# A change to a kernel

A Trainium2 kernel in raw Bass. Each change is traced through the code before it is run; then its result is given, and at the end why.

## The inputs

The reference program's inputs, by name, type and shape:

~~~text
x: float32 [3125, 256]
src: int32 [53125]
dst: int32 [53125]
edge_type_200: int32 [53125]
edge_weight: float32 [53125]
L0_gnn_Ws: float32 [4, 256, 64]
L0_gnn_bs: float32 [4, 64]
L0_gnn_aw: float32 [4, 129]
L0_gnn_ab: float32 [4]
L0_ffn_gate_w: float32 [256, 16]
L0_ffn_gate_b: float32 [16]
L0_ffn_w1: float32 [16, 256, 512]
L0_ffn_w2: float32 [16, 256, 512]
L0_ffn_w3: float32 [16, 512, 256]
L1_gnn_rel_emb: float32 [200, 256]
L1_gnn_weight_neighbor: float32 [256, 256]
L1_gnn_a: float32 [768, 1]
L1_gnn_W3: float32 [768, 768]
L1_gnn_loop_weight: float32 [256, 256]
L1_gnn_evolve_loop_weight: float32 [256, 256]
L1_ffn_attention_mask: float32 [8, 1, 1, 256]
L1_ffn_wr: float32 [256, 1]
L1_ffn_br: float32 [1]
L1_ffn_w1: float32 [256, 1024]
L1_ffn_b1: float32 [1024]
L1_ffn_w2: float32 [1024, 256]
L1_ffn_b2: float32 [256]
~~~

## The kernel

This version passes the check below. Parts that the changes do not touch are left out, as marked.

~~~python
from contextlib import ExitStack
import numpy as np
import concourse.bass as bass
from concourse import mybir
F32 = mybir.dt.float32
F32R = mybir.dt.float32r
BF16 = mybir.dt.bfloat16
I32 = mybir.dt.int32
U16 = mybir.dt.uint16
U8 = mybir.dt.uint8
ALU = mybir.AluOpType
ACT = mybir.ActivationFunctionType
AXX = mybir.AxisListType.X
N = 3125
E = 53125
D = 256
NT = 25
NP = NT * 128
NL = N - 24 * 128
EC = 416
ET = 440
# ... lines 22 to 24 left out
DUMP = N + 128
PADID = 60000.0
NX = 16
MT = 64
MT0 = 58
KK = 1561
WEX = 3072
GW = 458
UT = 13
FH = 1024
ROWB = 5 * 128
# ... lines 36 to 59 left out
    at, off = {}, 0
# ... lines 61 to 64 left out
CONST, CONST_AT = constants()
SP, POOL = "sp", "pool"
# ... lines 67 to 76 left out
        self.sem = sem
        self.items = []
        self.swap = None
        self.linked = False
    def __call__(self, op, *args, after=(), sem=None, inc=1, **kw):
        sem = sem or self.sem
        after = [a for a in after if a is not None]
# ... lines 84 to 89 left out
    def dma(self, out, in_, sem, *after, **kw):
        return self(self.eng.dma_start, out, in_, after=after, sem=sem, inc=16, **kw)
    def own(self, fn, *after):
        self.items.append((fn, (), {}, [a for a in after if a is not None], None, 0))
    def last(self):
        return (self.sem, self.sem.n)
    def emit(self, items=None, seen=None):
        seen = {} if seen is None else seen
        for op, args, kw, after, sem, inc in self.items if items is None else items:
# ... lines 99 to 109 left out
    def step(s):
        for k in range(len(stages) - 1, -1, -1):
            if 0 <= s - k < n:
                stages[k](s - k)
    return [lambda s=s: step(s) for s in range(n + len(stages) - 1)]
def build(nc, A, out, upto=99):
    ctx = ExitStack()
    with ctx:
        nsem = [0]
        def sb(name, shape, dt=F32, cx=ctx):
            nsem[0] += 1
            return cx.enter_context(nc.sbuf_tensor(f"{name}_{nsem[0]}", shape, dt))
        def ps(name, shape, cx, dt=F32):
            nsem[0] += 1
            return cx.enter_context(nc.psum_tensor(f"{name}_{nsem[0]}", shape, dt))
        def sem(name="s"):
            nsem[0] += 1
            return Sem(ctx.enter_context(nc.semaphore(f"{name}{nsem[0]}")))
        free = {SP: [], POOL: []}
        def sems(n, cx, kind=SP):
            got = [free[kind].pop() if free[kind] else sem() for _ in range(n)]
            cx.callback(free[kind].extend, got)
            return got
# ... lines 133 to 135 left out
        vec, act, pe, pool, sp = nc.vector, nc.scalar, nc.tensor, nc.gpsimd, nc.sync
        V, S, T, P, Y = (Queue(e, sem(k)) for e, k in ((vec, "v"), (act, "s"), (pe, "t"), (pool, "p"), (sp, "y")))
        everyone = (V, S, T, P, Y)
        def act_copy(out_, in_, *after, **kw):
            return S(act.activation, out_, in_, ACT.Copy, after=after, **kw)
# ... lines 141 to 143 left out
        def conditional(flag, ready, body):
            own = {}
            def swap(s):
                if id(s) not in own:
                    own[id(s)] = (sem("c"), s)
                return own[id(s)][0]
            kept = [(q.items, q.sem) for q in everyone]
# ... lines 151 to 153 left out
            done = barrier() + [(new, new.n) for new, _ in own.values()]
# ... lines 155 to 166 left out
        cst = sb("cst", [128, CONST.shape[1]])
        def C(name, rows=128, cols=None):
            o, w = CONST_AT[name]
            return cst[0:rows, o:o + (cols or w)]
        ident = C("ident")
        iota = C("iota")
        xs = sb("xs", [128, NT, D])
        mcol = sb("mcol", [128, 4, ET])
        maskc = sb("maskc", [128, ET])
# ... lines 176 to 183 left out
        rows_d = dram("rows_d", [512, ROWB], U8)
        rec_d = dram("rec_d", [EP, 4])
        acc_d = dram("acc_d", [4 * DUMP, 260])
        tn_d = dram("tn_d", [NP, D])
        y_d = dram("y_d", [2 * NP, D])
        tab_d = dram("tab_d", [NP, 257])
        lm_d = dram("lm_d", [NP, 512])
        LCH = [(5 * i, 5 * i + 5) for i in range(5)]
        def norm_stats(j, after, st):
            st["st", j] = V(vec.bn_stats, bst[:, j, :], xs[:, j, :], after=after)
        def norm_aggr(j, st):
            st["ag", j] = V(vec.bn_aggr, mv[:, j, :], bst[:, j, :], after=[st["st", j]])
            for a, b in LCH:
                if j == b - 1:
                    t = V(vec.tensor_scalar, rstd[:, a:b], mv[:, a:b, 1], 1e-5, None, ALU.add, after=[st["ag", j]])
                    st["sq", a] = S(act.activation, rstd[:, a:b], rstd[:, a:b], ACT.Sqrt, after=[t])
        def norm_scale(j, st):
            for a, b in LCH:
                if j == b - 1:
                    t = V(vec.reciprocal, rstd[:, a:b], rstd[:, a:b], after=[st["sq", a]])
                    t = V(vec.scalar_tensor_tensor, nmr[:, a:b], mv[:, a:b, 0], -1.0, rstd[:, a:b], ALU.mult, ALU.mult, after=[t])
                    for i in range(a, b):
                        st["ln", i] = t
# ... lines 207 to 219 stand in the diff
                def run():
# ... lines 221 to 228 left out
            def dve():
                n = [0]
                def step(i):
# ... lines 232 to 238 stand in the diff
                    step(vec.tensor_copy(pre[:, 0, 256:], bm[:]))
# ... lines 240 to 242 left out
                        c = 1 - c
# ... lines 244 to 259 stand in the diff
                    pool.indirect_dma_start(rec_d, bass.IndirectOffsetOnAxis(ap=posi[:, c:c + 1], axis=0), rec[:, c, :], None).then_inc(xs_.h, 16)
                pool.wait_ge(xs_.h, 16 * EC)
# ... lines 262 to 264 left out
        def prologue(front):
# ... lines 266 to 324 stand in the diff
                          A["L0_gnn_Ws"][:, 128 * k:128 * k + 128, :].rearrange("h p o -> p h o"), s1)
# ... lines 326 to 336 stand in the diff
                    bi_["n", j] = normalize(xn[:, j % 3], j, st, bi_.get(("tr", j - 3)))
                def t_transpose(j):
# ... lines 339 to 341 left out
                def t_evac(j):
                    bi_["ev", j] = act_copy(xT[:, j % 3].rearrange("p k t -> p (k t)"), PT[:, j % 2, 0:256],
# ... lines 344 to 369 stand in the diff
                ct_, junk = {}, {}
# ... lines 371 to 380 left out
                      accum_out=cnt[:, 25:26], after=[junk[9], b_t])
# ... lines 382 to 412 stand in the diff
                gm = sb("gm", [128, 3, 4, 24], F32, ph)
                q = sb("q", [128, 7, 4], F32, ph)
# ... lines 415 to 421 stand in the diff
                V(vec.tensor_tensor, ct[:, 0:24], st_[:, 1:25], st_[:, 0:24], ALU.subtract)
# ... lines 423 to 427 left out
                c = 0
# ... lines 429 to 444 stand in the diff
                V(vec.tensor_tensor, q[:, 3], q[:, 3], q[:, 4], ALU.subtract)
                left = V(vec.tensor_scalar, q[:, 3], q[:, 3], ct[:, 0:1], None, ALU.add)
# ... lines 447 to 457 stand in the diff
                                 bass.IndirectOffsetOnAxis(ap=qi[0:n, g:g + 1], axis=0), after=[qt, rec_out, z6], sem=gs[g], inc=16))
# ... lines 459 to 469 left out
                    jr_in = Y.dma(jrows[0:1, 0:3, 128 * g:128 * g + n], jrf[g:g + 1, :, 0:n], js, jq)
# ... lines 471 to 500 stand in the diff
                        m = T(pe.transpose, PSB[:, 128 * g:128 * g + 128], RF[:, a, g, :], ident, after=[tk] + evs[-1:])
                    evs.append(act_copy(mcol[:, a, :], PSB[:, 0:ET], m))
                    fill()
                fill(99)
                at_ = V(vec.tensor_copy, AS[:].rearrange("p k (h j) -> p k h j", h=4),
                        FT[:, :, :, 260:264].bitcast(F32).rearrange("p j k h -> p k h j"), after=[bi_["lo", NT - 1]])
                V(vec.tensor_scalar, maskc[:], mcol[:, 0, :], 128.0, None, ALU.is_lt, after=[evs[1]])
                V(vec.tensor_scalar, smd[:], mcol[:, 1, :], C("minus_dump"), None, ALU.add, after=[evs[0]])
                sm = V(vec.tensor_tensor, smd[:], smd[:], maskc[:], ALU.mult, after=[V.last()])
# ... lines 510 to 515 stand in the diff
            FT, AS, eterm, smd = front["FT"], front["AS"], front["eterm"], front["smd"]
# ... lines 517 to 526 stand in the diff
                U = sb("U", [128, 4, 2, 128], F32, ph)
                rk = sb("rk", [128, ET], F32, ph)
                ix = sb("ix", [128, ET], F32, ph)
                idx = sb("idx", [128, ET], I32, ph)
                OUT = sb("OUT", [128, 8, 260], F32, ph)
                PF = ps("pf", [128, 4, 512], ph)
                PT = ps("pt", [128, 2, 512], ph)
                PC = ps("pc", [128, 2, 512], ph)
                bs, ws = sems(NB, ph), sems(8, ph, POOL)
# ... lines 536 to 538 left out
                ready = front["ready"] + bar
# ... lines 540 to 555 stand in the diff
                                      after=[k["hi", g], k.get(("pr", g - 2))])
# ... lines 557 to 565 left out
                def feats(t):
# ... lines 567 to 574 left out
                    for c in range(2):
                        def mm(c=c):
# ... lines 577 to 607 left out
                    k["ix", g] = V(vec.tensor_tensor, idx[:, q4], ix[:, q4], C("dump"), ALU.add, after=[k["ia", g]])
                def combine(t):
                    k["cb", t] = T(pe.matmul, PC[:, t % 2, 0:260], U[:, t // 2 % 4, t % 2], FW[:, t // 2 % 4, t % 2], start=True, stop=True,
                                   after=[k["u", t // 2], k["sc", t // 2], k.get(("ev", t - 2))])
# ... lines 612 to 618 stand in the diff
                        feats(2 * p)
# ... lines 620 to 666 left out
        def x1_stage(mo, g1, bar):
            ph = ExitStack()
            with ph:
# ... lines 670 to 676 left out
                xT = sb("xT", [128, 3, 2, 128], F32, ph)
# ... lines 678 to 682 left out
                as_, ts = sems(4, ph), sems(4, ph)
                k, st = {}, {}
# ... lines 685 to 700 left out
                def norm(j):
                    k["n", j] = normalize(xn[:, j % 4], j, st, k.get(("tr", j - 4)), k.get(("st", j - 4)))
                def store(j):
# ... lines 704 to 710 left out
                def logits(j):
                    for c in range(2):
                        k["mm", j] = T(pe.matmul, PG[:, NX * j:NX * j + NX], xT[:, j % 3, c, :], gw[:, c, :], start=j == 0 and c == 0,
                                       stop=c == 1, skip_group_check=True, after=[k["ev", j], gw_in])
                for f in pipeline(NT, load, lambda j: None, add1, add2, recip, addx, lambda j: norm_stats(j, [k["x", j]], st),
                                  lambda j: norm_aggr(j, st), lambda j: norm_scale(j, st), *[lambda j: None] * 4, norm, store, transpose,
                                  evac, logits):
                    f()
                tn_out = [k["st", j] for j in range(NT - 4, NT)]
                L = sb("L", [128, NT, NX], F32, ph)
# ... lines 721 to 731 left out
                V(vec.tensor_tensor, L[:], PG[:, 0:NT * NX].rearrange("p (j e) -> p j e", e=NX), over_t(gb[:]), ALU.add, after=[k["mm", NT - 1]])
# ... lines 733 to 855 left out
                PS = ps("ps", [128, MT], ph)
# ... lines 857 to 865 left out
                t1 = sb("t1", [128, 2, MT], F32, ph)
# ... lines 867 to 888 left out
                    def dma(c=c, name=name):
                        f = D if c == 2 else 512
                        return sp.dma_start(WR[:, bass.ds(regs["yo"] + 1024 * c, 1024)].rearrange("p (k f) -> p k f", f=f),
                                            A[name][bass.ds(regs["ye"], 1)].rearrange("e (k p) f -> p (e k) f", p=128), cond=regs["yc"])
# ... lines 893 to 902 left out
        def experts(mo, g1, bar):
            ph = ExitStack()
            with ph:
# ... lines 906 to 908 left out
                XS = sb("XS", [128, 3, 2, D], F32R, ph)
                H1 = sb("H1", [128, 2, 512], F32, ph)
                HH = sb("HH", [128, 2, 512], F32, ph)
                HS = sb("HS", [128, 2, 2, 512], F32R, ph)
                OO = sb("OO", [128, 4, D], F32, ph)
                PH = ps("ph", [128, 2, 2, 512], ph)
# ... lines 915 to 1084 left out
        def x2_stage(mo, g1, bar):
            ph = ExitStack()
            with ph:
# ... lines 1088 to 1092 left out
                PF = ps("pf", [128, 3, 512], ph)
                ys, ts = sems(4, ph), sems(4, ph)
                prob, HT, s2p = mo["prob"], g1["HT"], g1["s2p"]
                k, st = {}, {}
# ... lines 1097 to 1104 left out
                def norm(j):
# ... lines 1106 to 1118 left out
                def store(j):
                    k["st", j] = Y.dma(tab_d[128 * j:128 * j + 128, :], TB[:, j % 4, 0:257], ts[j % 4], k["tb", j])
                    k["s2", j] = V(vec.tensor_copy, s2f[:, 0, j:j + 1], TB[:, j % 4, 257:258], after=[k["tb", j]])
                for f in pipeline(NT, load, lambda j: None, lambda j: add(j, 0), lambda j: add(j, 1), lambda j: norm_stats(j, [k["x", j]], st),
                                  lambda j: norm_aggr(j, st), lambda j: norm_scale(j, st), *[lambda j: None] * 4, norm, transpose,
                                  evac, product, table, store):
                    f()
                V.linked = True
                V(vec.tensor_copy, s2p[:, :, 0], s2f[:, 0])
# ... lines 1128 to 1131 left out
                return barrier() + [k["st", j] for j in range(NT - 4, NT)]
        def gnn1_loop(g1, bar):
            ph = ExitStack()
            with ph:
                NB, NR = 5, 16
                BC = sb("BC", [128, NB, 4, 128], U8, ph)
# ... lines 1138 to 1153 left out
                pre = V(vec.tensor_tensor, gix[:], mcol[:, 1, :], maskc[:], ALU.mult, after=bar)
# ... lines 1155 to 1157 left out
                gs, bs, lms = sems(NR, ph, POOL), sems(NB, ph), sems(3, ph)
# ... lines 1159 to 1165 left out
                def gather(t):
                    if t < 4 * end[0]:
                        k["ga", t] = P(pool.indirect_dma_start, RR[:, t % NR, 0:257], None, tab_d, bass.IndirectOffsetOnAxis(ap=gix[:, t:t + 1], axis=0),
                                       after=[*bar, pre, k.get(("acc", t - NR))], sem=gs[t % NR], inc=16)
# ... lines 1170 to 1315 left out
        def x3_stage(g1, ff, bar):
            ph = ExitStack()
            with ph:
                wrb = sb("wrb", [128, D], F32, ph)
                xn = sb("xn", [128, 4, D], F32, ph)
                jk = sb("jk", [128, 3, D], F32, ph)
# ... lines 1322 to 1336 left out
                def rows(j):
# ... lines 1338 to 1366 left out
                def norm(j):
                    k["n", j] = normalize(xn[:, j % 4], j, st, k.get(("st", j - 4)), k.get(("w", j - 4)), k.get(("x", j - 4)))
                def store(j):
                    k["st", j] = Y.dma(tn_d[128 * j:128 * j + 128, :], xn[:, j % 4], ts[j % 4], k["n", j])
                def weigh(j):
                    k["w", j] = V(vec.scalar_tensor_tensor, jk[:, j % 3], xn[:, j % 4], 1.0, wrb[:], ALU.mult, ALU.mult,
                                  accum_out=ff["wt"][:, j:j + 1], after=[k["n", j], w_in, k.get(("w", j - 3))])
                def add_n(j):
                    n = rows(j)
                    k["x", j] = P(pool.tensor_tensor, xs[0:n, j, :], xs[0:n, j, :], xn[0:n, j % 4], ALU.add, after=[k["n", j]])
                def result(j):
                    if j % 4 == 3:
                        Y.dma(out["out"][128 * j - 384:128 * j + 128, :].rearrange("(j p) d -> p j d", p=128), xs[:, j - 3:j + 1, :], os_, k["x", j])
                    if j == NT - 1:
                        k["out"] = Y.dma(out["out"][3072:N, :], xs[0:NL, 24, :], os_, k["x", j])
                for f in pipeline(NT, load, transpose, evac, relations, add_a, relu, add_b, add_c, add_d, lambda j: norm_stats(j, [k["d", j]], st),
                                  lambda j: norm_aggr(j, st), lambda j: norm_scale(j, st), *[lambda j: None] * 4, norm, store, weigh, add_n,
                                  result):
                    f()
                return barrier() + [k["st", j] for j in range(NT - 4, NT)] + [k["out"]]
        def select(ff, bar):
            ph = ExitStack()
            with ph:
# ... lines 1390 to 1410 left out
                PQ = ps("pq", [128, 2, 512], ph)
# ... lines 1412 to 1452 left out
                pf = sb("pf", [128, 2, NT], F32, ph)
# ... lines 1454 to 1465 left out
                PS = ps("ps", [128, 2, UT], ph)
# ... lines 1467 to 1476 left out
        def ffn(ff, bar):
            ph = ExitStack()
            with ph:
                gidx, slot, fh, fl = ff["gidx"], ff["slot"], ff["fh"], ff["fl"]
                XG = sb("XG", [128, UT, D], F32, ph)
                XS = sb("XS", [128, 2, 2, 2, 512], F32R, ph)
                GE = sb("GE", [128, 3, 512], F32, ph)
                HS = sb("HS", [128, 2, 2, 8, 512], F32R, ph)
# ... lines 1485 to 1487 left out
                PH = ps("ph", [128, 3, 512], ph)
# ... lines 1489 to 1498 left out
                def tokens(u):
# ... lines 1500 to 1506 left out
                    hi, lo = (XS[:, q % 2, a, :, 128 * i:128 * i + r] for a in range(2))
                    k["xh", u] = act_copy(hi, src, t, k.get(("up", q - 2)))
                    k["xl", u] = V(vec.tensor_tensor, lo, src, hi.bitcast(F32), ALU.subtract, after=[k["xh", u]])
                def up(q, c):
# ... lines 1511 to 1520 left out
                    hi, lo = (HS[:, q % 2, a, c, 0:n] for a in range(2))
                    k["gh", x] = V(vec.tensor_copy, hi, GE[:, x % 3, 0:n], after=[k["ge", x], k.get(("dn", 4 * q - 5))])
                    k["gl", x] = V(vec.tensor_tensor, lo, GE[:, x % 3, 0:n], hi.bitcast(F32), ALU.subtract, after=[k["gh", x]])
                def down(u):
# ... lines 1525 to 1533 left out
                    k["so", u] = P(pool.indirect_dma_start, out["out"], bass.IndirectOffsetOnAxis(ap=gidx[0:kept[u], u:u + 1], axis=0),
                                   OO[0:kept[u], u % 4], None, compute_op=ALU.add, after=[k["oo", u]], sem=ss[u % 4], inc=16)
# ... lines 1536 to 1549 left out
                Y.own(lambda: None, *[k["so", u] for u in range(UT - 4, UT)])
# ... lines 1551 to 1557 stand in the diff
        g1 = {"WX": sb("WX", [128, 2, 258]), "RP": sb("RP", [128, 2, D]), "s3b": sb("s3b", [128, 200]), "s3e": sb("s3e", [128, ET]),
              "jk": sb("jk", [128, 4, 200], BF16), "s3": []}
        mo = {"prob": sb("prob", [128, 2, NT]), "row": sb("mrow", [1, MT, 4], I32), "gidx": sb("gidx", [128, MT], I32),
              "sidx": sb("sidx", [128, MT], I32), "k": {}}
        wx = ExitStack()
# ... lines 1563 to 1586 left out
        if upto == 1:
            Y.dma(out["mcol"], mcol[:], sem(), *bar)
            Y.dma(out["JR"], jrows[0:1, JNODE, :], sem(), *bar)
            Y(sp.dma_start, out["rows"].rearrange("(a b) c -> a (b c)", a=128),
              rows_d.rearrange("(a b) c -> a (b c)", a=128), after=bar, sem=sem(), inc=16)
        if upto == 5:
            Y.dma(out["x3"], xs[:].rearrange("p j d -> p (j d)"), sem(), *bar)
        if upto == 4:
            Y.dma(out["x2"], xs[:].rearrange("p j d -> p (j d)"), sem(), *bar)
        if upto == 2:
            Y.dma(out["x1"], xs[:].rearrange("p j d -> p (j d)"), sem(), *bar)
        with nc.Block() as block:
            fin = [(s_, s_.n) for s_ in {id(i[4]): i[4] for i in Y.items if i[4] is not None and i[4] is not Y.sem}.values()]
            @block.sync
            def _(e):
# ... lines 1602 to 1605 left out
            def _(e):
# ... lines 1607 to 1633 left out
~~~

## The check

Each version is built for the chip and then run in the instruction-level simulator with its race detector on. The run must end, and the outputs must be finite and agree with the reference within bounds. A version can fail by a data race, a semaphore race, a deadlock, NaN or inf, wrong values, a read of memory that it has not written, or a refusal by the build. The simulator fills memory that was never written with NaN and refuses most reads of bytes that still belong to an earlier tile.

## Change 1, to the kernel above

~~~diff
--- before.py
+++ after.py
@@ -207,13 +207,11 @@
         def normalize(out_, j, st, *after):
             return S(act.activation, out_, xs[:, j, :], ACT.Identity, bias=nmr[:, j:j + 1], scale=rstd[:, j:j + 1],
                      after=[st["ln", j], *after])
-        def sort_records(ph, vflag, rec_out, rec, b0, first):
-            pre = sb("pre", [128, 2, 256 + EC], F32, ph)
+        def sort_records(ph, vflag, rec_out, rec, b0, first, PSC, pre):
             bm = sb("bm", [128, EC], F32, ph)
             pos = sb("pos", [128, EC], F32, ph)
             posi = sb("posi", [128, EC], I32, ph)
             off = sb("off", [128, 2], F32, ph)
-            PSC = ps("psc", [128, 512], ph)
             xv, xt, xs_ = sem(), sem(), sem()
             flag = vflag[1]
             def if_unsorted(q, body, *after):
@@ -232,7 +230,7 @@
                     n[0] += 1
                     i.then_inc(xv.h, 1)
                     vec.wait_ge(xv.h, n[0])
-                step(vec.memset(pre[:], 0.0))
+                step(vec.memset(pre, 0.0))
                 step(vec.memset(pos[:], 0.0))
                 for j in range(26):
                     step(vec.tensor_scalar(bm[:], b0[:, 0:EC], float(j), None, ALU.is_equal))
@@ -244,16 +242,16 @@
                     step(vec.tensor_copy(off[:, 0:1], pre[:, c, 255 + EC:256 + EC]))
                     vec.wait_ge(xt.h, j + 1)
                     if j < 25:
-                        step(vec.scalar_tensor_tensor(off[:, 1:2], PSC[:, 0:1], -1.0, first[:, j:j + 1], ALU.add, ALU.add))
+                        step(vec.scalar_tensor_tensor(off[:, 1:2], PSC, -1.0, first[:, j:j + 1], ALU.add, ALU.add))
                     else:
-                        step(vec.tensor_scalar(off[:, 1:2], PSC[:, 0:1], float(E - 1), None, ALU.add))
+                        step(vec.tensor_scalar(off[:, 1:2], PSC, float(E - 1), None, ALU.add))
                     step(vec.scalar_tensor_tensor(bm[:], pre[:, c, 256:], off[:, 1:2], bm[:], ALU.add, ALU.mult))
                     step(vec.tensor_tensor(pos[:], pos[:], bm[:], ALU.add))
                 step(vec.tensor_copy(posi[:], pos[:]))
             def tensor():
                 for j in range(26):
                     pe.wait_ge(xv.h, at_total[j])
-                    pe.matmul(PSC[:, 0:1], C("strict"), off[:, 0:1], start=True, stop=True).then_inc(xt.h, 1)
+                    pe.matmul(PSC, C("strict"), off[:, 0:1], start=True, stop=True).then_inc(xt.h, 1)
             def gpsimd():
                 pool.wait_ge(xv.h, at_pos)
                 for c in range(EC):
@@ -266,59 +264,61 @@
             FT, AS, eterm, smd = front["FT"], front["AS"], front["eterm"], front["smd"]
             ph = ExitStack()
             with ph:
-                tmp = sb("tmp", [128, 4, EC], I32, ph)
-                nxt = sb("nxt", [128, 1], I32, ph)
+                dsti = sb("dsti", [128, EC + 1], I32, ph)
+                tmp = sb("tmp", [128, 3, EC], I32, ph)
                 f0 = sb("f0", [128, EC], F32, ph)
                 b0 = sb("b0", [128, EC + 1], F32, ph)
                 bi = sb("bi", [128, EC + 1], I32, ph)
-                jk = sb("jk", [128, 6, EC], F32, ph)
+                jk = sb("jk", [128, 6, EC], BF16, ph)
                 cnt = sb("cnt", [128, 26], F32, ph)
                 rec = sb("rec", [128, EC, 4], F32, ph)
-                zero = sb("zero", [128, 1300], F32, ph)
+                zero = front["nil"]
+                tb = sb("tb", [128, 2, 16 + 25], F32, ph)
+                R = sb("R", [128, 4, 128, 4], F32, ph)
                 Wx = sb("Wx", [128, 2, 264], F32, ph)
                 awb = sb("awb", [128, 4, 129], F32, ph)
                 abb = sb("abb", [128, 4], F32, ph)
                 bxb = sb("bxb", [128, 264], F32, ph)
-                tw = sb("tw", [128, 2, 4, 64], F32, ph)
-                tb2 = sb("tb2", [128, 4, 64], F32, ph)
+                tw = sb("tw", [128, 2, 3, 4, 64], F32, ph)
+                bxr = sb("bxr", [1, 2, 264], F32R, ph)
+                oner = sb("oner", [1, 128], F32R, ph)
                 xn = sb("xn", [128, 3, D], F32, ph)
                 xT = sb("xT", [128, 3, 2, 128], F32, ph)
                 PSA = ps("psa", [128, 512], ph)
                 PSB = ps("psb", [128, 512], ph)
                 PT = ps("pt", [128, 2, 512], ph)
-                PF = ps("pf", [128, 3, 512], ph)
+                PF = ps("pf", [128, 4, 512], ph)
                 e_in = [A["dst"], A["src"], A["edge_type_200"], A["edge_weight"]]
-                z0 = P(pool.memset, tmp[:, 0, 293:EC], NP)
-                z1 = P(pool.memset, tmp[:, 1:4, 293:EC], 0)
-                z2 = P(pool.memset, nxt[:], NP)
-                def edge_load(q, a, s, t):
-                    o = tmp[:, a, :].bitcast(F32) if a == 3 else tmp[:, a, :]
-                    q.dma(o[0:127, :], e_in[a][0:127 * EC].rearrange("(p c) -> p c", c=EC), s, t)
-                    return q.dma(o[127:128, 0:E - 127 * EC], e_in[a][127 * EC:E].rearrange("(p c) -> p c", p=1), s)
-                s0 = sem()
-                edge_load(Y, 0, s0, z0)
-                Y.dma(nxt[0:126, :], A["dst"][EC:127 * EC].rearrange("(p c) -> p c", c=EC)[:, 0:1], s0, z2,
-                      allow_slow_non_contiguous=True)
-                dst_in = Y.dma(nxt[126:127, :], A["dst"][127 * EC:127 * EC + 1].rearrange("(p c) -> p c", p=1), s0)
-                cst_in = S.dma(cst[:], A["consts"], sem())
-                x_in = {}
+                LE = E - 127 * EC
+                z0 = P(pool.memset, dsti[:, LE:EC + 1], NP)
+                z1 = P(pool.memset, tmp[:, :, LE:EC], 0)
                 z3 = P(pool.memset, xs[:, 24, :], 0.0)
                 z4 = P(pool.memset, zero[:], 0.0)
-                for c, (a, b) in enumerate(LCH[:4]):
-                    t = (S, Y)[c % 2].dma(xs[:, a:b, :], A["x"][128 * a:128 * b, :].rearrange("(j p) d -> p j d", p=128), sem())
+                def edge_load(q, a):
+                    s = sem()
+                    o = tmp[:, a - 1, :].bitcast(F32) if a == 3 else tmp[:, a - 1, :]
+                    q.dma(o[0:127, :], e_in[a][0:127 * EC].rearrange("(p c) -> p c", c=EC), s, z1)
+                    return q.dma(o[127:128, 0:LE], e_in[a][127 * EC:E].rearrange("(p c) -> p c", p=1), s)
+                def x_load(q, c):
+                    a, b = LCH[c]
+                    s = sem()
+                    n = min(b, NT - 1)
+                    t = q.dma(xs[:, a:n, :], A["x"][128 * a:128 * n, :].rearrange("(j p) d -> p j d", p=128), s)
+                    if b == NT:
+                        t = q.dma(xs[0:NL, NT - 1, :], A["x"][128 * (NT - 1):N, :], s, z3)
                     for j in range(a, b):
                         x_in[j] = [t]
-                s1 = sem()
-                src_in = edge_load(Y, 1, s1, z1)
-                s1 = sem()
-                typ_in = edge_load(S, 2, s1, z1)
-                s1 = sem()
-                wgt_in = edge_load(S, 3, s1, z1)
-                s1 = sem()
-                S.dma(xs[:, 20:24, :], A["x"][2560:3072, :].rearrange("(j p) d -> p j d", p=128), s1)
-                t = S.dma(xs[0:NL, 24, :], A["x"][3072:N, :], s1, z3)
-                for j in range(20, 25):
-                    x_in[j] = [t]
+                x_in = {}
+                s0 = sem()
+                dst = A["dst"]
+                Y.dma(dsti[0:127, :], bass.AP(dst.tensor, dst.offset, [[EC, 127], [1, EC + 1]]), s0, z0)
+                dst_in = Y.dma(dsti[127:128, 0:LE], e_in[0][127 * EC:E].rearrange("(p c) -> p c", p=1), s0)
+                cst_in = Y.dma(cst[:], A["consts"], sem())
+                x_load(S, 0)
+                x_load(Y, 1)
+                src_in = edge_load(Y, 1)
+                typ_in = edge_load(S, 2)
+                wgt_in = edge_load(S, 3)
                 s1 = sem()
                 for k in range(2):
                     Y.dma(Wx[:, k, 0:256].rearrange("p (h o) -> p h o", h=4),
@@ -326,11 +326,20 @@
                 Y.dma(awb[:], A["L0_gnn_aw"].partition_broadcast(128), s1)
                 Y.dma(abb[:], A["L0_gnn_ab"].partition_broadcast(128), s1)
                 w_in = Y.dma(bxb[:, 0:256], A["L0_gnn_bs"].rearrange("h o -> (h o)").partition_broadcast(128), s1)
-                s1 = sem()
-                for c in range(4):
-                    Y.dma(acc_d[c * DUMP:c * DUMP + 3200, :].rearrange("(p a b) d -> p a (b d)", a=5, b=5),
-                          zero[:].unsqueeze(1).to_broadcast([128, 5, 1300]), s1, z4)
-                    front["z_acc"] = Y.dma(acc_d[c * DUMP + 3200:(c + 1) * DUMP, :], zero[0:DUMP - 3200, 0:260], s1)
+                x_load(Y, 2)
+                x_load(S, 3)
+                x_load(Y, 4)
+                zs = {id(Y): [sem() for _ in range(3)], id(P): sems(3, ph, POOL)}
+                zt = []
+                def clear(q, n):
+                    for i in range(len(zt), min(len(zt) + n, 20)):
+                        c, a = i // 5, i % 5
+                        o = acc_d[c * DUMP + 640 * a:c * DUMP + 640 * a + 640, :].rearrange("(p b) d -> p b d", b=5)
+                        s = zs[id(q)][i % 3]
+                        zt.append(q.dma(o, zero[:].unsqueeze(1).to_broadcast([128, 5, 260]), s, z4, *zt[-AHEAD:1 - AHEAD]))
+                        if a == 4:
+                            zt[-1] = q.dma(acc_d[c * DUMP + 3200:(c + 1) * DUMP, :], zero[0:DUMP - 3200, :], s)
+                AHEAD = 3
                 st = {}
                 bi_ = {}
                 def t_norm(j):
@@ -344,26 +353,29 @@
                                             bi_["tr", j], bi_.get(("mm", j - 3)))
                 def t_matmul(j):
                     for k in range(2):
-                        T(pe.matmul, PF[:, j % 3, 0:264], xT[:, j % 3, k, :], Wx[:, k, :], start=k == 0, stop=False,
-                          after=[bi_["ev", j], bi_["wx"], bi_.get(("lo", j - 3))])
-                    bi_["mm", j] = T(pe.matmul, PF[:, j % 3, 0:264], C("ones", 1), bxb[0:1, :], start=False, stop=True)
+                        T(pe.matmul, PF[:, j % 4, 0:264], xT[:, j % 3, k, :], Wx[:, k, :], start=k == 0, stop=False,
+                          after=[bi_["ev", j], bi_["wx"], bi_.get(("lo", j - 4))])
+                    for k in range(2):
+                        bi_["mm", j] = T(pe.matmul, PF[:, j % 4, 0:264], oner[:], bxr[:, k], start=False, stop=k == 1)
                 def t_hi(j):
-                    bi_["hi", j] = act_copy(FT[:, j, 0, :], PF[:, j % 3, 0:264], bi_["mm", j])
+                    bi_["hi", j] = act_copy(FT[:, j, 0, :], PF[:, j % 4, 0:264], bi_["mm", j])
                 def t_lo(j):
-                    bi_["lo", j] = V(vec.tensor_tensor, FT[:, j, 1, :], PF[:, j % 3, 0:264], FT[:, j, 0, :].bitcast(F32), ALU.subtract,
+                    bi_["lo", j] = V(vec.tensor_tensor, FT[:, j, 1, :], PF[:, j % 4, 0:264], FT[:, j, 0, :].bitcast(F32), ALU.subtract,
                                      after=[bi_["hi", j]])
                 steps = pipeline(NT, lambda j: norm_stats(j, x_in[j], st), lambda j: norm_aggr(j, st), lambda j: norm_scale(j, st),
                                  *[lambda j: None] * 4, t_norm, t_transpose, t_evac, t_matmul, t_hi, t_lo)
                 at = [0]
+                F_ = [2, 2, 3, 1, 1, 4, 4, 3]
                 def fill(n=1):
+                    kept, V.linked = V.linked, False
                     for _ in range(n):
                         if at[0] < len(steps):
                             steps[at[0]]()
                             at[0] += 1
+                    V.linked = kept
                 V.linked = True
-                V(vec.tensor_copy, f0[:], tmp[:, 0, :], after=[dst_in])
-                f_t = V(vec.tensor_single_scalar, bi[:, 0:EC], tmp[:, 0, :], 7, ALU.logical_shift_right)
-                V(vec.tensor_single_scalar, bi[:, EC:EC + 1], nxt[:], 7, ALU.logical_shift_right)
+                f_t = V(vec.tensor_copy, f0[:], dsti[:, 0:EC], after=[dst_in])
+                V(vec.tensor_single_scalar, bi[:], dsti[:], 7, ALU.logical_shift_right)
                 V(vec.tensor_copy, b0[:], bi[:])
                 V.linked = False
                 b_t = V.last()
@@ -382,31 +394,35 @@
                 V(vec.memset, cnt[:, 0:1], 0.0)
                 t = V(vec.tensor_scalar, cnt[:, 13:25], cnt[:, 13:25], -0.5, 0.5 * EC, ALU.mult, ALU.add, after=[ct_[11]])
                 m0 = T(pe.matmul, PSA[:, 0:26], C("ones"), cnt[:], start=True, stop=True, after=[t, cst_in])
-                P.linked = True
-                for c, o in ((256, 64), (260, 0)):
-                    for k in range(2):
-                        P(pool.tensor_tensor, tw[:, k], Wx[:, k, 0:256].rearrange("p (h o) -> p h o", h=4), awb[:, :, o:o + 64], ALU.mult,
-                          after=[w_in, V.last()])
-                        V(vec.tensor_reduce, Wx[:, k, c:c + 4], tw[:, k], AXX, ALU.add, after=[P.last()])
-                    P(pool.tensor_tensor, tb2[:], bxb[:, 0:256].rearrange("p (h o) -> p h o", h=4), awb[:, :, o:o + 64], ALU.mult,
-                      after=[V.last()])
-                    V(vec.tensor_reduce, bxb[:, c:c + 4], tb2[:], AXX, ALU.add, after=[P.last()])
-                P.linked = False
+                parts = []
+                for i, o in enumerate((64, 0)):
+                    for k in range(3):
+                        w = (Wx[:, k, 0:256] if k < 2 else bxb[:, 0:256]).rearrange("p (h o) -> p h o", h=4)
+                        parts.append(P(pool.tensor_tensor, tw[:, i, k], w, awb[:, :, o:o + 64], ALU.mult, after=[w_in]))
+                r2 = P(pool.tensor_copy, rec[:, :, 3], tmp[:, 2, :].bitcast(F32), after=[wgt_in])
+                z5 = P(pool.memset, tb[:], 0.0)
+                z6 = P(pool.memset, R[:, 3], 0.0)
+                for i, c in enumerate((256, 260)):
+                    V(vec.tensor_reduce, Wx[:, :, c:c + 4], tw[:, i, 0:2], AXX, ALU.add, after=[parts[3 * i + 2]])
+                    bt = V(vec.tensor_reduce, bxb[:, c:c + 4], tw[:, i, 2], AXX, ALU.add)
+                V(vec.tensor_copy, bxr[:, 0], bxb[0:1], after=[bt])
+                V(vec.tensor_copy, oner[:], C("ones", 1))
+                V(vec.tensor_tensor, bxr[:, 1], bxb[0:1], bxr[:, 0].bitcast(F32), ALU.subtract, after=[V.last()])
                 bi_["wx"] = V.last()
-                fill(2)
-                act_copy(rec[:, :, 0], tmp[:, 0, :], dst_in)
-                act_copy(rec[:, :, 1], tmp[:, 1, :], src_in)
-                r1 = act_copy(rec[:, :, 2], tmp[:, 2, :], typ_in)
-                r2 = V(vec.tensor_copy, rec[:, :, 3], tmp[:, 3, :].bitcast(F32), after=[wgt_in])
+                fill(F_[0])
+                act_copy(rec[:, :, 0], dsti[:, 0:EC], dst_in)
+                act_copy(rec[:, :, 1], tmp[:, 0, :], src_in)
+                r1 = act_copy(rec[:, :, 2], tmp[:, 1, :], typ_in)
+                clear(Y, F_[6])
                 s1 = sem()
                 Y.dma(rec_d[0:128 * EC, :].rearrange("(p c) a -> p (c a)", p=128), rec[:].rearrange("p c a -> p (c a)"), s1, r1, r2)
                 rec_out = Y.dma(rec_d[128 * EC:EP, :], zero[0:128, 0:4], s1, z4)
-                fill(2)
+                clear(Y, F_[7])
+                fill(F_[1])
                 st_ = sb("st_", [128, 26], F32, ph)
                 ct = sb("ct", [128, 25], F32, ph)
                 nt = sb("nt", [128, 25], F32, ph)
                 ni = sb("ni", [128, 25], I32, ph)
-                tb = sb("tb", [128, 2, 16 + 25], F32, ph)
                 dc = sb("dc", [128, 24], F32, ph)
                 vi = sb("vi", [1, 2], I32, ph)
                 ge = sb("ge", [128, 4, 24], F32, ph)
@@ -415,7 +431,6 @@
                 qi = sb("qi", [128, 4], I32, ph)
                 def bc4(ap):
                     return ap.unsqueeze(1).to_broadcast([128, 4, 24])
-                z5 = P(pool.memset, tb[:], 0.0)
                 V.linked = True
                 V(vec.tensor_copy, st_[:], PSA[:, 0:26], after=[m0])
                 vflag = V(vec.tensor_copy, vi[0:1, 0:1], st_[0:1, 25:26])
@@ -429,16 +444,20 @@
                 for k in (1, 2, 4, 8, 16):
                     V(vec.tensor_tensor, tb[:, 1 - c, 16:41], tb[:, c, 16:41], tb[:, c, 16 - k:41 - k], ALU.add)
                     c = 1 - c
+                    if k in (1, 8):
+                        fill(F_[3])
                 tbc = tb[:, c, 16:41]
                 V(vec.tensor_tensor, dc[:], ct[:, 1:25], ct[:, 0:24], ALU.subtract)
                 V(vec.tensor_tensor, ge[:], C("tile").unsqueeze(2).to_broadcast([128, 4, 24]), bc4(tbc[:, 1:25]), ALU.is_ge)
                 for k, ap in enumerate((ct[:, 0:24], nt[:, 0:24], dc[:])):
                     V(vec.tensor_tensor, gm[:, k], ge[:], bc4(ap), ALU.mult)
+                fill(F_[4])
                 V(vec.tensor_reduce, q[:, 0], ge[:], AXX, ALU.add)
                 V(vec.tensor_reduce, q[:, 1:4], gm[:], AXX, ALU.add)
                 V(vec.tensor_tensor, q[:, 4], C("tile"), q[:, 2], ALU.subtract)
                 V(vec.tensor_scalar, q[:, 4], q[:, 4], 128.0, None, ALU.mult)
                 V(vec.tensor_tensor, q[:, 1], q[:, 1], q[:, 4], ALU.add)
+                fill(F_[4])
                 V(vec.tensor_tensor, vi[0:1, 1:2], tbc[0:1, 24:25], nt[0:1, 24:25], ALU.add)
                 V(vec.tensor_single_scalar, more[0:1, 0:1], vi[0:1, 1:2], 4 * NG0, ALU.is_gt)
                 qt = V(vec.tensor_scalar, qi[:], q[:, 1], float(EP - 128), None, ALU.min)
@@ -447,11 +466,11 @@
                 jb = V(vec.tensor_scalar, q[:, 5], q[:, 0], -128.0, None, ALU.mult)
                 V.linked = False
                 jt = T(pe.transpose, PSA[0:4, 128:256], q[:, 0], ident, after=[jb])
-                sort_records(ph, (vflag, vi), rec_out, rec, b0, st_)
-                R = sb("R", [128, 4, 128, 4], F32, ph)
+                RF = sb("RF", [128, 4, 4, 128], F32, ph)
+                sort_records(ph, (vflag, vi), rec_out, rec, b0, st_, PSA[:, 300:301],
+                             RF[:].rearrange("p a g s -> p (a g s)")[:, 0:2 * (256 + EC)].rearrange("p (a c) -> p a c", a=2))
                 gs = sems(4, ph, POOL)
                 gat = []
-                z6 = P(pool.memset, R[:, 3], 0.0)
                 for g in range(4):
                     n = 128 if g < 3 else ET - 384
                     gat.append(P(pool.indirect_dma_start, R[0:n, g].rearrange("p s a -> p (s a)"), None, rec_d,
@@ -471,30 +490,27 @@
                 front["jr"] = jr_in
                 mk = sb("mk", [128, 4, 128], F32, ph)
                 mk2 = sb("mk2", [128, 4, 128], F32, ph)
-                RF = sb("RF", [128, 4, 4, 128], F32, ph)
                 RU = sb("RU", [128, 4, ROWB], U8, ph)
                 U2 = sb("U2", [128, 4, 2, 128], U16, ph)
                 mt = V(vec.tensor_tensor, mk[:], C("iota", cols=128).unsqueeze(1).to_broadcast([128, 4, 128]),
                        q[:, 3].unsqueeze(2).to_broadcast([128, 4, 128]), ALU.is_lt, after=[left])
                 mt = V(vec.tensor_scalar, mk2[:], mk[:], -PADID, PADID, ALU.mult, ALU.add, after=[mt])
-                fill(2)
-                t0 = V(vec.tensor_tensor, RF[:, 1], R[:, :, :, 1], mk[:], ALU.mult, after=gat + [mt])
-                t = [V(vec.scalar_tensor_tensor, RF[:, 0, g], R[:, g, :, 0], q[:, 5, g:g + 1], mk[:, g], ALU.add, ALU.mult, after=[jb])
-                     for g in range(4)][-1]
-                t0 = V(vec.tensor_tensor, RF[:, 1], RF[:, 1], mk2[:], ALU.add, after=[t0])
+                t3 = P(pool.tensor_tensor, RF[:, 3], R[:, :, :, 3], mk[:], ALU.mult, after=gat + [mt])
+                t2 = P(pool.tensor_tensor, RF[:, 2], R[:, :, :, 2], mk2[:], ALU.add)
+                clear(P, F_[5])
+                fill(F_[2])
+                t0 = V(vec.tensor_tensor, RF[:, 1], R[:, :, :, 1], mk2[:], ALU.max, after=gat + [mt])
                 wide = RU[:, :, 384:640].bitcast(U16)
                 u1 = act_copy(wide, RF[:, 1], t0)
-                t1 = V(vec.tensor_tensor, RF[:, 0], RF[:, 0], mk2[:], ALU.add, after=[t])
+                t1 = [V(vec.scalar_tensor_tensor, RF[:, 0, g], R[:, g, :, 0], q[:, 5, g:g + 1], mk2[:, g], ALU.add, ALU.max, after=[jb])
+                      for g in range(4)][-1]
                 u0 = V(vec.tensor_scalar, RU[:, :, 0:128], RF[:, 0], 255.0, None, ALU.min, after=[t1])
-                t3 = V(vec.tensor_tensor, RF[:, 3], R[:, :, :, 3], mk[:], ALU.mult)
                 V(vec.tensor_single_scalar, U2[:, :, 0], wide, 127, ALU.bitwise_and, after=[u1])
                 u1 = V(vec.tensor_single_scalar, U2[:, :, 1], wide, 7, ALU.logical_shift_right)
                 u1 = act_copy(RU[:, :, 128:384], U2[:].rearrange("p g a s -> p g (a s)"), u1)
                 rs = sem()
                 rows_out = Y.dma(rows_d.rearrange("(g p) a -> p g a", p=128), RU[:], rs, u0, u1)
                 front["rows"] = rows_out
-                t2 = P(pool.tensor_tensor, RF[:, 2], R[:, :, :, 2], mk[:], ALU.mult, after=gat + [mt])
-                t2 = P(pool.tensor_tensor, RF[:, 2], RF[:, 2], mk2[:], ALU.add, after=[t2])
                 evs = []
                 for n, (a, tk) in enumerate(((1, t0), (0, t1), (3, t3), (2, t2))):
                     for g in range(4):
@@ -510,6 +526,8 @@
                 for h in range(4):
                     et = P(pool.tensor_scalar, eterm[:, :, h], mcol[:, 3, :], awb[:, h, 128:129], abb[:, h:h + 1], ALU.mult, ALU.add,
                            after=[evs[2]])
+                clear(P, 99)
+                front["zero"] = [zt[5 * c:5 * c + 5] for c in range(4)]
                 front["ready"] = [at_, sm, et, evs[3]]
                 return barrier() + [jr_in, rows_out]
         def gnn0_loop(front, bar):
@@ -517,10 +535,7 @@
             ph = ExitStack()
             with ph:
                 NB = 4
-                BC = sb("BC", [128, NB, 4, ROWB], U8, ph)
-                OX = sb("OX", [128, 2, 4, 2, 128], F32R, ph)
-                hA = sb("hA", [128, 512], BF16, ph)
-                hT = sb("hT", [128, 2, 512], BF16, ph)
+                BC, OX, hA, hT = (front[n] for n in ("BC", "OX", "hA", "hT"))
                 pr = sb("pr", [128, 2, 512], F32, ph)
                 sc = sb("sc", [128, 2, 2, 8], F32, ph)
                 FW = sb("FW", [128, 4, 2, 260], F32, ph)
@@ -540,16 +555,16 @@
                 FTf = FT[:].rearrange("p j k c -> p (j k c)")
                 def load(g):
                     if g < end[0]:
-                        k["bc", g] = Y.dma(BC[:, g % NB], rows_d[4 * g:4 * g + 4].partition_broadcast(128), bs[g % NB], *bar,
+                        k["bc", g] = Y.dma(BC[:, g % NB], rows_d[4 * g:4 * g + 4].partition_broadcast(128), bs[g % NB], front["rows"],
                                            k.get(("u", 2 * (g - NB) + 1)), k.get(("hi", g - NB)))
                 def onehot(g):
                     if g < end[0]:
                         k["oh", g] = V(vec.tensor_scalar, OX[:, g % 2], BC[:, g % NB, :, 0:256].rearrange("p i (a s) -> p i a s", a=2), C("iotap"),
-                                       None, ALU.is_equal, after=[k["bc", g], k.get(("f", 4 * g - 5)), *bar])
+                                       None, ALU.is_equal, after=[k["bc", g], k.get(("f", 4 * g - 5))])
                 def high(g):
                     if g < end[0]:
                         k["hi", g] = S(act.activation, hA[0:100], BC[0:100, g % NB, :, 256:384], ACT.Abs, bias=C("minus_hi", 100),
-                                       after=[k["bc", g], k.get(("h", g - 1)), *bar])
+                                       after=[k["bc", g], k.get(("h", g - 1))])
                 def high2(g):
                     if g < end[0]:
                         k["h", g] = S(act.activation, hT[0:100, g % 2], hA[0:100], ACT.Relu, bias=1.0, scale=-1.0,
@@ -612,7 +627,7 @@
                 def scatter(t):
                     k["ev", t] = act_copy(OUT[:, t % 8, :], PC[:, t % 2, 0:260], k["cb", t], k.get(("out", t - 8)))
                     k["out", t] = P(pool.indirect_dma_start, acc_d, bass.IndirectOffsetOnAxis(ap=idx[:, t:t + 1], axis=0), OUT[:, t % 8, :],
-                                    None, compute_op=ALU.add, after=[k["ev", t], k["ix", t // 4], front["z_acc"], k.get(("out", t - 4))],
+                                    None, compute_op=ALU.add, after=[k["ev", t], k["ix", t // 4], k.get(("out", t - 4)), *(front["zero"][t] if t < 4 else ())],
                                     sem=ws[t % 8], inc=16)
                 def sources(p):
                     if p < 2 * end[0]:
@@ -1551,7 +1566,9 @@
         fx = ExitStack()
         with fx:
             front = {"FT": sb("FT", [128, NT, 2, 264], F32R, fx), "AS": sb("AS", [128, 2, 100], F32R, fx),
-                     "eterm": sb("eterm", [128, ET, 4], F32, fx), "smd": sb("smd", [128, ET], F32, fx)}
+                     "eterm": sb("eterm", [128, ET, 4], F32, fx), "smd": sb("smd", [128, ET], F32, fx), "nil": sb("nil", [128, 260], F32, fx),
+                     "BC": sb("BC", [128, 4, 4, ROWB], U8, fx), "OX": sb("OX", [128, 2, 4, 2, 128], F32R, fx),
+                     "hA": sb("hA", [128, 512], BF16, fx), "hT": sb("hT", [128, 2, 512], BF16, fx)}
             bar = prologue(front)
             if upto >= 2:
                 bar = gnn0_loop(front, bar)
~~~

### Trace

1. Hunks in diff order.
   - `sort_records` takes `PSC` and `pre` from its caller. They are `PSA[:, 300:301]` and the first 1344 floats of `RF`.
   - The prologue loads `dst` into `dsti` [128, 417]. `tmp` has 3 rows, `jk` is BF16, `zero` is `front["nil"]` [128, 260], `PF` has 4 banks, and `bxr`/`oner` are F32R.
   - Loads are reordered. The clear of `acc_d` becomes 20 pieces (`clear`) on Y, then P, with `zs` semaphores.
   - `t_matmul` adds the bias by two F32R matmuls. `tw` products go to P in one batch.
   - `fill` calls go into the linked V chain.
   - The record masks use `max` with `mk2`. `t2`/`t3` move to P.
   - `gnn0_loop` takes `BC, OX, hA, hT` from `front`, drops `*bar` in three places, and the scatter waits on `front["zero"][t]` for t < 4.

2. Loads. `LE` = 53125 - 52832 = 293. The overlapping source pattern ends at 126*416 + 416 = 52832, inside `dst`. `z0` fills columns 293..416 with 3200 before the first DMA, and the second DMA writes partition 127, columns 0..292. Every byte of `dsti` is written. `x_load` of chunk 4 puts tiles 20..23 and then 125 rows of tile 24 on one semaphore, and the token is the full 32. This closes.

3. PSUM. PSA 1 + PSB 1 + PT 2 + PF 4 = 8 banks, which is exactly the memory. Can `PSC` in PSA collide? In the sort, TensorE waits for `xv` and V waits for `xt` before reading, so they alternate. The Trainium skill's PSUM page says `first_mm` clears bits and not data, so `jt`'s columns 128:256 survive. Which engine reads `jt` afterwards is in left-out lines. If it is V, its queue runs after the sort and the question closes; otherwise it stays open.

4. `pre` in `RF`. It needs 2*672 = 1344 of 2048 floats. `t3` writes `RF[:, 3]`, outside those floats; `t2` writes `RF[:, 2]` behind `t3` on P, and `t3` waits for `mt`, a V operation queued after the sort whose V steps each waited for completion. No overlap in time.

5. Bias matmuls. `bxr[:, 0]` is copied after `bt`. `bxr[:, 1]` waits on `V.last()`, which follows the copy, and `bi_["wx"]` covers both. Hi plus lo restores the bias. `oner` reads `C("ones", 1)` on V without naming `cst_in`. V has waited on `ct_[11]`, and whether that operation waited for the constants is in left-out lines.
   `t_matmul(j)` waits for `("lo", j - 4)`, the last reader of bank j % 4, which the pipeline issues earlier. No deadlock arises.

6. Masks. `mk2` is 0 for a kept slot and 60000 otherwise. A source index and a shifted destination stay below 60000, so `max` picks the same values as multiply-and-add did. `t2` gives type + 60000 for padding, which still matches no type. `t2` has no `after`, but follows `t3` on P, which waited for `gat` and `mt`. The BF16 `jk` holds only the counts' elementwise output, while `cnt` stays F32. Values agree.

7. `fill` inside the chain. It saves `V.linked`, clears it and restores it. The next linked operation waits on V's last token, which lies later than the chain's own. Harmless.

8. Clears, by hand. `zt[-3:-2]` is empty for lengths 0..2 and is `zt[i-3]` from i = 3 on. Y takes i = 0..3, then 4..6. P takes 7..10, then 11..19. Rows: 5*640 = 3200 plus 53 gives DUMP = 3253. Piece i uses `zs[id(q)][i % 3]`, and its predecessor on that semaphore has been waited for. A piece with a = 4 issues two DMAs and keeps the second token, the full count. Within the prologue the counts are sound.

9. Who waits for the last pieces? DMA 18 waits for 15 and DMA 19 for 16, so at the end of the prologue pieces 17, 18 and 19 may be in flight. The return is `barrier() + [jr_in, rows_out]`. `barrier`'s body is left out; `last()` returns only the queue's own `(self.sem, self.sem.n)`, and these DMAs count on `zs`. The only printed wait for pieces 17..19 is scatter 3, through `front["zero"][3]` = `zt[15:20]`.

10. Where do `zs` go when `ph` closes? `sems(3, ph, POOL)` registers `cx.callback(free[kind].extend, got)`, and `gs = sems(4, ph, POOL)` registers later. An ExitStack runs callbacks last first, so the free list becomes gs0..gs3, zs0, zs1, zs2. `gnn0_loop` then calls `ws = sems(NB, ph), sems(8, ph, POOL)` and pops from the end: `ws[0]` = zs2, `ws[1]` = zs1, `ws[2]` = zs0, `ws[3]` = gs3.

11. First trips of `scatter`.
    - Scatter 0 increments zs2 by 16. It waits for `ev`, `ix` and `zt[0..4]`, all Y's pieces. Piece 17 (17 % 3 = 2) may still owe its 16 on zs2.
    - Scatter 1 increments zs1, where piece 19's two DMAs may be owed; its extra waits are `zt[5..9]`.
    - Scatter 2 increments zs0, where piece 18 may be owed; its extra waits are `zt[10..14]`.
    - Scatter 3 then waits for zs2 at piece 17's value, and likewise for 18 and 19.

    Take zs2's base B before piece 17. Scatter 3 waits for B + 16, and both piece 17 and scatter 0 add 16, so scatter 0 alone, or a mixture, can meet the wait.

12. Does queue order save it? Both DMAs are issued from Pool. The Trainium skill's DMA page says two DMAs on one queue are not ordered in completion, and warns that two in flight sharing a semaphore let the later one's increments fill the earlier one's count. No printed wait on piece 17 precedes scatter 0. The fault follows: scatter 3 may add into copy 3 of `acc_d` before its clear lands. Before the change, only gs came back, and every one of those gathers was waited for through `gat`.

13. Remaining: `load` waits for `front["rows"]`, and `BC`, `OX`, `hA`, `hT` lie in `fx`, apart from prologue tiles. Other V and S operations in `gnn0_loop` may have relied on `onehot` or `high` for `bar`; their `after` lists are left out. Engine and memory for `r2` (Pool, SBUF to SBUF) are legal. SBUF's total cannot be formed.

14. Weighing. The clears' values and rows are right. The certain structural fault is the returned `zs` semaphores, incremented by scatters 0..2 while waits for pieces 17..19 are outstanding. It is an ordering fault on every build of this program, so a semaphore race is the forecast. Less certain are a missing `bar` in hidden lines and the shared PSA bank.

Verdict before the run: it fails with a semaphore race (chance of passing: 27 in 100).

### Result

The version failed with a semaphore race.

~~~text
SemaphoreRace: Pool (I-60661) waits for semaphore $121 s64 >= 80, which can be met by Pool (I-60639) (incremented it to 80) and also by Pool (I-60649) (incremented it to 96): on hardware the wait may pass after either.
~~~

## Trying a fix

Steps 10 and 11 found this. 80 is piece 17's total on `zs2` (16+16+32+16) and piece 18's on `zs0` (32+16+16+16); 96 is scatter 0's or 2's. I-60661 is likely scatter 3's wait. The semaphores must stay out of `ws`.

~~~diff
--- before.py
+++ after.py
@@ -330,5 +330,5 @@
                 x_load(S, 3)
                 x_load(Y, 4)
-                zs = {id(Y): [sem() for _ in range(3)], id(P): sems(3, ph, POOL)}
+                zs = {id(Y): [sem() for _ in range(3)], id(P): sems(3, fx, POOL)}
                 zt = []
                 def clear(q, n):
~~~

`fx` spans `gnn0_loop`, so `ws` can take none of the three clear semaphores, and scatter 3 waits for pieces 17 to 19 before they return. `gnn0_loop` needs three more new semaphores; `gnn1_loop` takes 16 Pool ones, so the final total likely stays the same. The main risk is a second fault behind this one: a dropped `bar` that left-out waits relied on, or the shared PSA bank. Chance of passing: 77 in 100.

The patched version passed the check.

The pass confirms that keeping `zs` out of `ws` removes the race; the patched version was not run on a chip. It cures the fault and adds no wait: scatters 0 to 2 may still overlap pieces 17 to 19. It gives up only early reuse of three semaphores. "must stay out of `ws`" is too strong: scatter 0 waiting for `zt[17:20]` would also order the counts.

## Why change 1 failed

Where a wait for a pending DMA could also be met by the next user's increments, a semaphore may go back to a pool only when those increments are ordered after the waits for its pending DMAs, or after the increments that those waits count. This comes from the message and from the Trainium skill's DMA page, by which two DMAs in flight on one semaphore can fill each other's count. Before the change, the waits through `gat` protected every Pool semaphore that the closing `ph` gave back.

A chip is exposed too: a mixture of both DMAs' engine increments can release scatter 3 before the clear of copy 3 has landed, and the late clear would erase sums.

The trace in hindsight. Steps 10 and 11 decided it, and their pop order and missing waits hold.

Step 1 says that `t2`/`t3` move to P. Only `t3` moves from V to P: `t2` was on P before the change. Nothing in the verdict rests on this.

Step 2 miscounts: `NL = N - 24 * 128` is 3125 - 3072 = 53, so `x_load` of chunk 4 brings 53 rows of tile 24, not 125. The token of 32 and the verdict do not depend on it.

One phrase in step 11 fails for a chip: "scatter 0 alone, or a mixture, can meet the wait". By the DMA page each engine's increment lands after that engine's earlier writes, and a DMA issued from Pool posts on all 16 engines, so only the mixture can do it there; the checker counts either increment.

The result settles step 9's doubt: the hidden `barrier` did not order the clear that the message reports before the scatter's increment. Step 7 rests on the hidden meaning of `linked`. The patched version keeps the change's other lines, so its pass shows that on the paths that ran the check finds no fault in `jt` in PSA, the constants of step 5 or the dropped `bar`; an untaken `if_unsorted` branch, with `PSC` in PSA, is not covered. It does not show which left-out lines protect them, and it proves nothing for a chip.

To carry over. When a DMA's wait is moved out of the scope that lent its semaphore, check whether closing that scope returns the semaphore to a pool, and which later DMA increments it before the wait is met.
